# A change to a kernel

A Trainium2 kernel in raw Bass. Each change is traced through the code before it is run; then its result is given, and at the end why.

## The inputs

From the reference program:

~~~python
kernel_name = 'mk_gnn_ffn_d2_gnn_r8_99e1e2'
~~~

The reference program's inputs, by name, type and shape:

~~~text
x: float32 [1250, 512]
src: int32 [20000]
dst: int32 [20000]
L0_gnn_W: float32 [512, 1536]
L0_ffn_gate_w: float32 [512, 8]
L0_ffn_w1: float32 [8, 512, 256]
L0_ffn_w2: float32 [8, 256, 256]
L0_ffn_w3: float32 [8, 256, 512]
L0_ffn_n1: float32 [8, 256]
L0_ffn_n2: float32 [8, 256]
L1_gnn_W: float32 [512, 512]
L1_gnn_b: float32 [512]
L1_gnn_gamma: float32 [512]
L1_gnn_beta: float32 [512]
L1_ffn_w_gating: float32 [512, 6]
L1_ffn_gamma: float32 [512]
L1_ffn_w1: float32 [6, 512, 256]
L1_ffn_w2: float32 [6, 256, 512]
~~~

## The kernel

This version passes the check below. Parts that the changes do not touch are left out, as marked.

~~~python
from contextlib import ExitStack
import concourse.bass as bass
from concourse import mybir
F32 = mybir.dt.float32
BF16 = mybir.dt.bfloat16
I32 = mybir.dt.int32
U32 = mybir.dt.uint32
U16 = mybir.dt.uint16
ALU = mybir.AluOpType
ACT = mybir.ActivationFunctionType
X_AXIS = mybir.AxisListType.X
N, E = 1250, 20000
P, T = 125, 10
D, C = 512, 4
# ... lines 15 to 23 left out
TM = 128
E0, H0, K0 = 8, 256, 2
MT0 = (K0 * N + E0 * (TM - 1)) // TM
E1, H1 = 6, 256
MT1 = (N + E1 * (TM - 1)) // TM
LANES = 3
LN_EPS, RMS_EPS, GATE_EPS = 1e-5, 1e-6, 1e-9
assert E == EP * ET and N == P * T and MT0 % LANES == 0 and MT1 % LANES == 0
assert WIN * EP < 2 ** SHIFT and GEN_WIN * EP < 2 ** SHIFT and ET % GEN_WIN == 0
PIECES = ((0, 512), (512, 1024), (1024, N))
# ... lines 34 to 49 left out
def above_zero(eng, sem, value):
    if not (isinstance(value, int) and value <= 0):
        eng.wait_ge(sem, value)
def gnn_moe_kernel(nc, x, src, dst, L0_gnn_W, L0_ffn_gate_w, L0_ffn_w1, L0_ffn_w2, L0_ffn_w3,
                   L0_ffn_n1, L0_ffn_n2, L1_gnn_W, L1_gnn_b, L1_gnn_gamma, L1_gnn_beta,
                   L1_ffn_w_gating, L1_ffn_gamma, L1_ffn_w1, L1_ffn_w2, out):
    counts_d = nc.dram_tensor("counts_d", (N, N), F32).ap()
    logs_d = nc.dram_tensor("logs_d", (N, N), F32).ap()
    slots0_d = nc.dram_tensor("slots0_d", (MT0 * TM, D), F32).ap()
    slots1_d = nc.dram_tensor("slots1_d", (MT1 * TM, D), F32).ap()
    made0_d = nc.dram_tensor("made0_d", (MT0 * TM, D), F32).ap()
    made1_d = nc.dram_tensor("made1_d", (MT1 * TM, D), F32).ap()
    with ExitStack() as ctx:
# ... lines 63 to 66 left out
        X = sb("X", [P, T, D])
        XN = sb("XN", [P, T, D])
        XT = sb("XT", [128, C, N])
        R_W = sb("R_W", [128, 6144])
        R_B = sb("R_B", [128, 22500])
        R_A = sb("R_A", [128, 7680])
# ... lines 73 to 84 left out
        idx_f = R_B[0:80, 2500:3250].rearrange("p (k e) -> p k e", k=3)
        src_f = R_B[0:80, 3250:3500]
        upper = R_B[0:80, 3500:3750]
        span_diag = R_B[0:80, 3750:4070].rearrange("p (k q) -> p k q", k=4)
        span_tmp = R_B[0:T, 4100:4100 + 5 * ET].rearrange("p (k t) -> p k t", k=5)
        packed = R_A[0:P, 0:HALF].bitcast(I32)
        unpacked = R_A[0:P, 650:650 + N].bitcast(I32)
        CT = R_A[0:P, 1900:1900 + N]
        lnCT = R_A[0:P, 3150:3150 + N]
        penalty = R_A[0:P, 4400:4400 + N]
        stage = R_A[0:P, 5650:5650 + N].rearrange("p (i n) -> p i n", i=T)
        idxT = R_B[0:EP, 6300:6300 + 3 * ET].rearrange("p (k t) -> p k t", k=3)
        win = R_B[0:EP, 6800:6800 + 3 * GEN_WIN].rearrange("p (k t) -> p k t", k=3)
        zero_rows = R_B[:, 7000:7512]
        ln_stage = R_B[0:P, 12500:12500 + N].rearrange("p (i n) -> p i n", i=T)
        sumCT = R_B[0:P, 5000:5000 + N]
        W1E = R_B[:, 0:8192].rearrange("p (e n) -> p e n", e=E0)
        W2E = R_B[:, 8192:12288].rearrange("p (e n) -> p e n", e=E0)
        W3E = R_B[:, 14308:22500].rearrange("p (e n) -> p e n", e=E0)
        N1B = R_W[:, 0:2048]
        N2B = R_W[:, 2048:4096]
        WG = R_W[:, 4096:6144].rearrange("p (c n) -> p c n", c=C)
        def lane(off, n):
            return [R_A[:, 2560 * k + off:2560 * k + off + n] for k in range(LANES)]
        xs, xsT, act1, h1n, h2n, hT, ys = (lane(0, 512), lane(512, 512), lane(1024, 256), lane(1280, 256),
                                           lane(1536, 256), lane(1792, 256), lane(2048, 512))
        CS_A = XT[0:P, :, :]
        CS_B = XN[:, :, :].rearrange("p i d -> p (i d)")[:, 0:C * N].rearrange("p (i n) -> p i n", i=C)
        CS_C = R_B[0:P, 10000:10000 + (T - 2 * C) * N].rearrange("p (i n) -> p i n", i=T - 2 * C)
# ... lines 114 to 123 stand in the diff
        rows = [R_A[0:P, D * n:D * n + D] if n < 12 else R_B[0:P, D * (n - 12):D * (n - 12) + D]
                for n in range(K0 * T)]
        count_rows = [R_B[0:P, 14308 + N * k:14308 + N * k + N] for k in range(5)]
        ident = sb("ident", [128, 128])
        zeros_b = sb("zeros_b", [1, 640], BF16)
# ... lines 129 to 137 left out
        inv_in = sb("inv_in", [P, T])
        inv_out = sb("inv_out", [P, T])
# ... lines 140 to 142 left out
        stats = sb("stats", [128, T, 6])
        mv = sb("mv", [128, T, 2])
        rstd = sb("rstd", [128, T])
        half_pow = sb("half_pow", [128, T])
        before = sb("before", [128, 128])
        ones = sb("ones", [128, 128])
        gate_w = sb("gate_w", [128, C, 8])
        logits = R_A[0:P, 6900:6980].rearrange("p (a b) -> p a b", a=10)
        top = R_A[0:P, 6980:7060].rearrange("p (a b) -> p a b", a=10)
        top_i = R_A[0:P, 7060:7140].bitcast(U32).rearrange("p (a b) -> p a b", a=10)
        pick = R_A[0:P, 7140:7160].rearrange("p (a b) -> p a b", a=10)
        iota8 = sb("iota8", [P, 8])
        iotaT = sb("iotaT", [1, MT0])
        mask = R_A[0:P, 7160:7400].rearrange("p (a b c) -> p a b c", a=3, b=10)
        place = R_A[0:128, 7400:7480].rearrange("p (a b) -> p a b", a=10)
        cnt = sb("cnt", [128, 5, 8])
        cnt_i = sb("cnt_i", [128, 8], I32)
        owner = R_B[0:1, 12288:12288 + 8 * MT0].rearrange("p (t e) -> p t e", e=8)
        owner_f = sb("owner_f", [1, MT0])
        owner_i = sb("owner_i", [1, MT0], I32)
# ... lines 163 to 165 left out
        sq = [R_B[:, 12544 + H0 * k:12544 + H0 * k + H0] for k in range(LANES)]
        ssum = sb("ssum", [128, LANES])
        rms = sb("rms", [128, LANES])
        ps = ctx.enter_context(nc.psum_tensor("ps", [128, 8 * 512], F32))
        def bank(b, rows=128, cols=512, off=0):
            return ps[0:rows, 512 * b + off:512 * b + off + cols]
        normed = [XN[:, i, :] for i in range(T)]
        names = """x_in edges_in w_in wg_in consts zero_made zeros_out
# ... lines 174 to 176 left out
            ct_turned lnct_turned ct_moved lnct_moved counts_out
            dve_chain ln_stat ln_rstd xn_made xt_turned xt_moved v_turned v_moved
            qk_made qk_moved s_made z_made p_made p_turned pt_moved_a pt_moved_v o_made ot_moved ot_turned
            rden_made x_added x_stored
            gate_in w1e_in w2e_in w3e_in nrm_in log_made mask_made rank_made gen_fold
# ... lines 182 to 192 stand in the diff
        def S(n):
            return s[n]
        block = ctx.enter_context(nc.Block())
        count_rows_in = [sem(f"count_rows_in{k}") for k in range(5)]
# ... lines 197 to 204 stand in the diff
            sp.dma_start(raw_idx[:, 1, :], src.rearrange("(q e) -> q e", q=80)).then_inc(S("edges_in"), 16)
            sp.dma_start(X[:, :, :], x.rearrange("(i p) d -> p i d", p=P)).then_inc(S("x_in"), 16)
            sp.dma_start(Wqkv, L0_gnn_W.rearrange("(c p) n -> p c n", c=C)).then_inc(S("w_in"), 16)
            sp.dma_start(gate_w[:, :, :], L0_ffn_gate_w.rearrange("(c p) n -> p c n", c=C)).then_inc(S("gate_in"), 16)
            sp.wait_ge(S("zero_made"), 1)
            for d, n in ((slots0_d, MT0), (slots1_d, MT1)):
                sp.dma_start(d.rearrange("(t p) d -> p t d", p=TM),
                             zero_rows.unsqueeze(1).to_broadcast([TM, n, D])).then_inc(S("zeros_out"), 16)
            def store_counts(b):
                sp.wait_ge(S("ct_moved"), 3 * b + 3)
                sp.dma_start(counts_d[:, bass.ds(b * P, P)].rearrange("(i p) d -> p i d", p=P),
                             stage).then_inc(S("counts_out"), 16)
                sp.wait_ge(S("lnct_moved"), 3 * b + 3)
                sp.dma_start(logs_d[:, bass.ds(b * P, P)].rearrange("(i p) d -> p i d", p=P),
                             ln_stage).then_inc(S("logs_out"), 16)
# ... lines 220 to 225 left out
            sp.wait_ge(S("logs_out"), 16 * T)
# ... lines 227 to 229 left out
            for i in range(T):
                if i > 4:
                    sp.wait_ge(S("deg_out_made"), i - 4)
                sp.dma_start(count_rows[i % 5], counts_d[i * P:i * P + P, :]).then_inc(count_rows_in[i % 5], 16)
            load_logs(2)
            load_logs(3)
            sp.wait_ge(S("deg_out_made"), T)
# ... lines 237 to 242 left out
            for e in range(E0):
                sp.dma_start(W1E[:, e, :].rearrange("p (c n) -> p c n", c=C),
                             L0_ffn_w1[e].rearrange("(c p) n -> p c n", c=C)).then_inc(S("w1e_in"), 16)
# ... lines 246 to 250 left out
            sp.dma_start(WG, L1_gnn_W.rearrange("(c p) n -> p c n", c=C)).then_inc(S("wg_in"), 16)
            def mix_loads(slots, made, groups, ins, turned, outs, moved, meanwhile=None):
                def load(t, k, wait):
                    if wait is not None:
                        sp.wait_ge(turned, wait)
                    sp.dma_start(xs[k][:, :], slots[bass.ds(t * TM, TM), :]).then_inc(ins[k], 16)
                def store(t, k, g):
                    sp.wait_ge(moved, g * LANES + k + 1)
                    sp.dma_start(made[bass.ds(t * TM, TM), :], ys[k][:, :]).then_inc(outs[k], 16)
                for k in range(LANES):
                    load(k, k, None)
                with sp.Fori(0, groups - 1) as g:
                    for k in range(LANES):
                        load(g * LANES + LANES + k, k, g * LANES + k + 1)
                    for k in range(LANES):
                        store(g * LANES + k, k, g)
                if meanwhile is not None:
                    meanwhile()
                for k in range(LANES):
# ... lines 270 to 284 stand in the diff
            for e in range(E1):
                sp.dma_start(W1B[:, e, :].rearrange("p (c n) -> p c n", c=C),
                             L1_ffn_w1[e].rearrange("(c p) n -> p c n", c=C)).then_inc(S("w1b_in"), 16)
            sp.dma_start(GAM1, L1_ffn_gamma.partition_broadcast(128)).then_inc(S("gam_in"), 16)
# ... lines 289 to 300 stand in the diff
            sp.wait_ge(S("out_done"), 16 * T)
            sp.wait_ge(S("zeros_out"), 32)
        @block.tensor
        def _(pe):
            pe.wait_ge(S("consts"), 1)
            pe.wait_ge(S("idx_step"), 5)
            for k in range(3):
                for r in range(2):
                    ins = pe.transpose(bank(6, EP, 80, (2 * k + r) * 80), idx_f[:, k, EP * r:EP * r + EP],
                                       ident[0:80, 0:80])
# ... lines 311 to 315 left out
            for k in range(2):
                ins = pe.matmul(bank(7, 1, T, 320 + 16 * k), spans[:, 6 + k:7 + k], ident[0:T, 0:T],
# ... lines 318 to 347 left out
            def fast_block(b, buf, after):
                above_zero(pe, S("packed_out"), b - 1)
# ... lines 350 to 360 left out
            with pe.Else():
                pe.nop().then_inc(S("gen_free"), GROUP)
                def general_block(b):
                    for w in range(ET // GEN_WIN):
                        above_zero(pe, S("gen_step"), b * (ET // GEN_WIN) + w)
# ... lines 366 to 369 left out
                    general_block(b)
            pe.end_ifs()
            def route(i, n_exp):
                for c in range(C):
                    ins = pe.matmul(bank(2, P, n_exp, 8 * i), XT[:, c, i * P:i * P + P],
# ... lines 375 to 382 stand in the diff
                        ins = pe.transpose(bank(i % 2, 128, P, c * P), source[i][:, c * 128:c * 128 + 128],
                                           ident[0:P, 0:P])
                    ins.then_inc(S("xt_turned"), 1)
# ... lines 386 to 391 stand in the diff
            pe.wait_ge(S("xt_moved"), T)
            pe.wait_ge(S("lnct_moved"), 3 * T)
            n = 0
            for part in (1, 0):
                for j in range(4):
                    for q, (a, z) in enumerate(PIECES):
                        above_zero(pe, S("qk_moved"), n - 3)
                        for c in range(C):
                            w = part * D + j * 128
                            ins = pe.matmul(bank(2 + n % 4, 128, z - a), Wqkv[:, c, w:w + 128], XT[:, c, a:z],
                                            start=c == 0, stop=c == C - 1)
                        ins.then_inc(S("qk_made"), 1)
                        n += 1
            for i in range(T):
                above_zero(pe, S("v_moved"), i - 1)
                for c in range(C):
                    ins = pe.matmul(bank(i % 2, P), XT[:, c, i * P:i * P + P], Wqkv[:, c, 2 * D:3 * D],
                                    start=c == 0, stop=c == C - 1)
# ... lines 410 to 453 left out
            def turn_output(u):
# ... lines 455 to 457 left out
                pe.transpose(bank(4 + n % 3, P, 128), OT[u % 2], ident[:, :]).then_inc(S("ot_turned"), 1)
# ... lines 459 to 492 left out
            def mix0(g, guard):
# ... lines 494 to 496 left out
                for k in lanes_:
                    pe.wait_ge(xs_in[k], 16 * g + 16)
                    turn_lane(k, 2 * k, xs[k], C, S("xs_turned"))
                for k in lanes_:
# ... lines 501 to 503 left out
                    expert_product(k, 2 * k + 1, xsT[k], W1E, e[k], C, H0, S("h1_made"))
# ... lines 505 to 514 left out
                    pe.wait_ge(S("n2_made"), g * LANES + k + 1)
                    turn_lane(k, 2 * k, h2n[k], 2, S("h2_turned"))
                for k in lanes_:
                    pe.wait_ge(S("h2_moved"), g * LANES + k + 1)
                    expert_product(k, 2 * k + 1, hT[k], W3E, e[k], 2, D, S("y_made"))
            mix0(0, False)
# ... lines 521 to 553 stand in the diff
            pe.wait_ge(S("slot1_made"), 1)
            pe.wait_ge(S("w1b_in"), 16 * E1)
            pe.wait_ge(S("w2b_in"), 16 * E1)
            def mix1(g, guard):
                lanes_ = range(LANES)
# ... lines 559 to 565 stand in the diff
                    if guard:
                        pe.wait_ge(S("yy_moved"), g * LANES + k + 1 - LANES)
                    expert_product(k, 2 * k + 1, xsT[k], W1B, e[k], C, H1, S("hh_made"))
                for k in lanes_:
                    pe.wait_ge(S("gg_made"), g * LANES + k + 1)
                    turn_lane(k, 2 * k, act1[k], 2, S("gg_turned"))
                for k in lanes_:
                    pe.wait_ge(S("gg_moved"), g * LANES + k + 1)
                    expert_product(k, 2 * k + 1, hT[k], W2B, e[k], 2, D, S("yy_made"))
            mix1(0, False)
            with pe.Fori(1, MT1 // LANES) as g:
                mix1(g, True)
        @block.scalar
        def _(act):
            act.wait_ge(S("ctl_ready"), 1)
            all_hold = act.value_load(ctl[0:1, T:T + 1], min_val=0, max_val=1)
            def move_packed(b, buf):
                act.wait_ge(S("slots_free"), b * WIN + (WIN + GROUP))
                above_zero(act, S("unpacked_out"), b)
                act.activation(packed, ps[0:P, 1024 * buf:1024 * buf + HALF], ACT.Copy)\
                   .then_inc(S("packed_out"), 1)
            def counts_and_logs(b):
                act.wait_ge(S("unpacked_out"), b + 1)
                above_zero(act, S("lnct_turned"), 3 * b)
                act.activation(CT, unpacked, ACT.Copy, accum_out=deg_in[:, bass.ds(b, 1)])\
# ... lines 591 to 593 left out
                above_zero(act, S("counts_out"), b * 16)
                for q, (a, z) in enumerate(TPIECES):
                    act.wait_ge(S("ct_turned"), 3 * b + q + 1)
                    act.activation(stage[:, a:z, :],
                                   bank(4 + q, P, (z - a) * P).rearrange("p (i n) -> p i n", n=P), ACT.Copy)\
                       .then_inc(S("ct_moved"), 1)
                above_zero(act, S("logs_out"), b * 16)
                for q, (a, z) in enumerate(TPIECES):
                    act.wait_ge(S("lnct_turned"), 3 * b + q + 1)
                    act.activation(ln_stage[:, a:z, :],
                                   bank(4 + q, P, (z - a) * P).rearrange("p (i n) -> p i n", n=P), ACT.Copy)\
# ... lines 605 to 613 left out
                    move_packed(b + 1, 1)
                counts_and_logs(T - 1)
            with act.Else():
                counts_and_logs(0)
                with act.Fori(1, T) as b:
                    counts_and_logs(b)
# ... lines 620 to 631 stand in the diff
            for part in (1, 0):
                for j in range(4):
                    for q, (a, z) in enumerate(PIECES):
                        act.wait_ge(S("qk_made"), n + 1)
                        act.activation((KT if part else QT)[:, j, a:z], bank(2 + n % 4, 128, z - a), ACT.Copy,
                                       scale=1.0 if part else DH ** -0.5).then_inc(S("qk_moved"), 1)
# ... lines 638 to 643 left out
            def move_block(u, b):
                act.wait_ge(S("p_turned"), BLOCKS * u + b + 1)
                above_zero(act, S("o_made"), u - 1)
                act.activation(PT[u % 2][:, 4 * b:4 * b + 4, :],
                               bank(4 + RING_AT["block", u, b] % 3, P, 4 * P).rearrange("p (i n) -> p i n", n=P),
                               ACT.Copy).then_inc(S("pt_moved_a"), 1)
            def move_output(u):
                act.wait_ge(S("o_made"), u + 1)
                above_zero(act, S("ot_turned"), u - 1)
                act.activation(OT[u % 2], bank(7, 128, P), ACT.Copy).then_inc(S("ot_moved"), 1)
# ... lines 654 to 664 left out
            move_rows(T)
            act.wait_ge(S("gate_step"), 1)
            act.activation(gates[:, 0, :], gates[:, 0, :], ACT.Exp).then_inc(S("gate_exp"), 1)
            def mix0(g):
                lanes_ = range(LANES)
                for k in lanes_:
                    act.wait_ge(S("xs_turned"), g * LANES + k + 1)
                    act.activation(xsT[k], bank(2 * k), ACT.Copy).then_inc(S("xs_moved"), 1)
                for k in lanes_:
                    act.wait_ge(S("h1_made"), g * LANES + k + 1)
                    act.activation(act1[k], bank(2 * k + 1, TM, H0), ACT.Gelu).then_inc(S("g1_made"), 1)
                for k in lanes_:
                    act.wait_ge(S("h1_turned"), g * LANES + k + 1)
                    act.activation(hT[k], bank(2 * k, 128, 256), ACT.Copy).then_inc(S("h1_moved"), 1)
                for k in lanes_:
                    act.wait_ge(S("h2_made"), g * LANES + k + 1)
                    act.activation(act1[k], bank(2 * k + 1, TM, H0), ACT.Gelu).then_inc(S("g2_made"), 1)
                for k in lanes_:
                    act.wait_ge(S("h2_turned"), g * LANES + k + 1)
# ... lines 684 to 701 stand in the diff
                lanes_ = range(LANES)
                for k in lanes_:
                    act.wait_ge(S("z_turned"), g * LANES + k + 1)
                    act.activation(xsT[k], bank(2 * k), ACT.Copy).then_inc(S("z_moved"), 1)
                for k in lanes_:
                    act.wait_ge(S("hh_made"), g * LANES + k + 1)
                    act.activation(act1[k], bank(2 * k + 1, TM, H1), ACT.Gelu).then_inc(S("gg_made"), 1)
                for k in lanes_:
                    act.wait_ge(S("gg_turned"), g * LANES + k + 1)
                    act.activation(hT[k], bank(2 * k, 128, 256), ACT.Copy).then_inc(S("gg_moved"), 1)
            with act.Fori(0, MT1 // LANES) as g:
                mix1(g)
        @block.gpsimd
        def _(pool):
            c = [0]
            def link(ins):
                c[0] += 1
                ins.then_inc(S("pool_chain"), 1)
                pool.wait_ge(S("pool_chain"), c[0])
            pool.memset(zero_rows, 0.0).then_inc(S("zero_made"), 1)
            pool.memset(ident[:, :], 0.0)
            pool.memset(ones[:, :], 1.0)
            pool.memset(half_pow[:, :], -0.5)
# ... lines 725 to 740 left out
            def rstd_all(waited, n, eps, made):
                pool.wait_ge(waited, n)
                link(pool.tensor_scalar(rstd[0:P, :], mv[0:P, :, 1], 1.0, eps, ALU.mult, ALU.add))
                pool.tensor_tensor(rstd[0:P, :], rstd[0:P, :], half_pow[0:P, :], ALU.pow).then_inc(made, 1)
# ... lines 745 to 748 left out
            pool.wait_ge(S("xn_made"), 2 * T)
            for k in range(K0):
                for i in range(T):
                    pool.indirect_dma_start(slots0_d, bass.IndirectOffsetOnAxis(ap=slot[:, k, i:i + 1], axis=0),
                                            XN[:, i, :], None).then_inc(S("rows_out"), 16)
            pool.wait_ge(S("deg_out_made"), T)
            link(pool.tensor_scalar(inv_in[:, :], deg_in[:, :], 1.0, None, ALU.max))
            link(pool.tensor_scalar(inv_out[:, :], deg_out[:, :], 1.0, None, ALU.max))
            pool.tensor_tensor(inv_in[:, :], inv_in[:, :], half_pow[0:P, :], ALU.pow)
            pool.tensor_tensor(inv_out[:, :], inv_out[:, :], half_pow[0:P, :], ALU.pow).then_inc(S("degi_made"), 1)
            def inverse_rms(n, step, made, k):
                pool.wait_ge(step, n)
                pool.tensor_tensor(rms[:, k:k + 1], ssum[:, k:k + 1], half_pow[:, 0:1], ALU.pow).then_inc(made, 1)
            with pool.Fori(0, MT0 // LANES) as g:
# ... lines 763 to 766 left out
            for k in range(LANES):
                pool.wait_ge(y_out[k], 16 * (MT0 // LANES))
            pool.wait_ge(S("y_made"), MT0)
            def rstd_tile(waited, n, i, scale, made):
                r = rstd[0:P, i:i + 1]
                pool.wait_ge(waited, n)
                link(pool.tensor_scalar(r, mv[0:P, i, 1:2], 1.0, LN_EPS, ALU.mult, ALU.add))
                if scale is None:
                    pool.tensor_tensor(r, r, half_pow[0:P, 0:1], ALU.pow).then_inc(made, 1)
                else:
                    link(pool.tensor_tensor(r, r, half_pow[0:P, 0:1], ALU.pow))
                    pool.tensor_tensor(r, r, scale, ALU.mult).then_inc(made, 1)
            for i in range(T + 4):
                if i > 3:
                    n = i - 4
                    rstd_tile(S("ln_stat"), 2 * T + n + 1, n, inv_out[:, n:n + 1], S("ln_rstd"))
                for k in range(K0 if i < T else 0):
                    pool.indirect_dma_start(rows[K0 * i + k], None, made0_d,
# ... lines 785 to 805 stand in the diff
                                        bass.IndirectOffsetOnAxis(ap=slot[:, 0, i:i + 1], axis=0))\
                    .then_inc(rows_in[i], 16)
        @block.vector
        def _(dve):
            c = [0]
            def link(ins):
                c[0] += 1
                ins.then_inc(S("dve_chain"), 1)
                dve.wait_ge(S("dve_chain"), c[0])
# ... lines 815 to 820 left out
            dve.scalar_tensor_tensor(idx_f[:, 1, :], upper, -float(HALF), src_f, ALU.mult, ALU.add)\
               .then_inc(S("idx_step"), 1)
            dve.tensor_scalar(idx_f[:, 2, :], upper, float(2 ** SHIFT - 1), 1.0, ALU.mult, ALU.add)\
# ... lines 824 to 829 left out
            for k in range(4):
                dve.tensor_scalar(span_diag[:, k, :], ident[0:80, 0:80], bounds[:, k:k + 1], None, ALU.mult)\
# ... lines 832 to 855 left out
            def row_stats(source, i):
                link(dve.bn_stats(stats[0:P, i, :], source[:, i, :]))
                dve.bn_aggr(mv[0:P, i, :], stats[0:P, i, :]).then_inc(S("ln_stat"), 1)
# ... lines 859 to 861 left out
            def layer_norm_rows(n, source, scale=None):
                dve.wait_ge(S("ln_rstd"), n)
                for i in range(T):
                    if scale is None:
                        dve.tensor_scalar(XN[:, i, :], source[:, i, :], mv[0:P, i, 0:1], rstd[0:P, i:i + 1],
                                          ALU.subtract, ALU.mult).then_inc(S("xn_made"), 1)
# ... lines 868 to 882 left out
            def floor_one(b):
                dve.wait_ge(S("ct_made"), b + 1)
                dve.tensor_scalar(lnCT, CT, 1.0, None, ALU.max).then_inc(S("max_made"), 1)
                dve.tensor_scalar(penalty, CT, 0.5, NEG, ALU.is_lt, ALU.mult).then_inc(S("pen_made"), 1)
            def log_counts(b):
                dve.wait_ge(S("ln_made"), b + 1)
                dve.wait_ge(S("pen_made"), b + 1)
                dve.tensor_tensor(lnCT, lnCT, penalty, ALU.add).then_inc(S("lnct_made"), 1)
            def hot_group(g0, w0, hot, free):
                for k in range(GROUP):
                    dve.wait_ge(free, g0 + k + 1)
                    dve.tensor_scalar(oh_dst[:, k, :], iota_dst, win[:, 0, w0 + k:w0 + k + 1], None, ALU.is_equal)
                    dve.tensor_scalar(oh_src[:, k, :], iota_src, win[:, 1, w0 + k:w0 + k + 1],
                                      win[:, 2, w0 + k:w0 + k + 1], ALU.is_equal, ALU.mult).then_inc(hot, 1)
# ... lines 897 to 921 left out
            with dve.Else():
                NW = ET // GEN_WIN
                with dve.Fori(0, T) as b:
                    for w in range(NW):
# ... lines 926 to 940 left out
                        else:
                            dve.tensor_tensor(sumCT, sumCT, unpacked, ALU.add).then_inc(S("gen_fold"), 1)
# ... lines 943 to 951 left out
            for i in range(T):
# ... lines 953 to 955 left out
                dve.tensor_copy(XN[:, i, :], bank(i % 2, P)).then_inc(S("v_moved"), 1)
# ... lines 957 to 979 left out
            def inverse_den(u):
# ... lines 981 to 985 left out
                dve.scalar_tensor_tensor(rden[:, two], neg_max[:, two], -0.1 * NEG, rden[:, two],
                                         ALU.is_lt, ALU.mult).then_inc(S("rden_made"), 1)
            def add_output(u):
# ... lines 989 to 992 left out
                for h in range(2):
                    xa = X[:, i, (2 * j + h) * DH:(2 * j + h) * DH + DH]
                    dve.scalar_tensor_tensor(xa, bank(4 + n % 3, P, DH, h * DH),
                                             rden[:, 2 * (u % 2) + h:2 * (u % 2) + h + 1], xa,
                                             ALU.mult, ALU.add).then_inc(S("x_added"), 1)
            def out_degree(i):
                dve.wait_ge(count_rows_in[i % 5], 16 * (i // 5) + 16)
                dve.tensor_reduce(deg_out[:, i:i + 1], count_rows[i % 5], X_AXIS, ALU.add)\
                   .then_inc(S("deg_out_made"), 1)
# ... lines 1002 to 1039 left out
            dve.tensor_tensor(gates[:, 0, :], top[:, :, 1], top[:, :, 0], ALU.subtract).then_inc(S("gate_step"), 1)
# ... lines 1041 to 1081 left out
            def mix0(g):
# ... lines 1083 to 1093 left out
                for k in lanes_:
                    n = g * LANES + k + 1
                    dve.wait_ge(S("rms_made"), n)
                    dve.scalar_tensor_tensor(h1n[k], act1[k], rms[:, k:k + 1], N1B[:, bass.ds(e[k] * H0, H0)],
                                             ALU.mult, ALU.mult).then_inc(S("n1_made"), 1)
# ... lines 1099 to 1106 left out
                for k in lanes_:
                    n = g * LANES + k + 1
                    dve.wait_ge(S("rms2_made"), n)
                    dve.scalar_tensor_tensor(h2n[k], act1[k], rms[:, k:k + 1], N2B[:, bass.ds(e[k] * H0, H0)],
                                             ALU.mult, ALU.mult).then_inc(S("h2_scaled"), 1)
                    dve.wait_ge(S("h2_scaled"), n)
                    dve.tensor_tensor(h2n[k], h2n[k], h1n[k], ALU.add).then_inc(S("n2_made"), 1)
                for k in lanes_:
                    n = g * LANES + k + 1
                    dve.wait_ge(S("y_made"), n)
                    above_zero(dve, y_out[k], g * 16)
                    dve.tensor_copy(ys[k], bank(2 * k + 1)).then_inc(S("y_moved"), 1)
            mix0(0)
            with dve.Fori(1, MT0 // LANES) as g:
                mix0(g)
            def add_rows(i, n, gate, nth):
                dve.scalar_tensor_tensor(X[:, i, :], rows[n], gate, X[:, i, :],
                                         ALU.mult, ALU.add).then_inc(S("rows_added"), 1)
                dve.wait_ge(S("rows_added"), nth)
            def rows_over_root(i):
                dve.wait_ge(S("ln_rstd"), 2 + i + 1)
                dve.tensor_scalar(HS[i], X[:, i, :], mv[0:P, i, 0:1], rstd[0:P, i:i + 1],
                                  ALU.subtract, ALU.mult).then_inc(S("hs_made"), 1)
            for i in range(T):
                dve.wait_ge(rows_in[i], 16 * K0)
                for k in range(K0):
                    add_rows(i, K0 * i + k, gates[:, 2 + k, i:i + 1], K0 * i + k + 1)
                row_stats(X, i)
                if i:
                    rows_over_root(i - 1)
# ... lines 1137 to 1184 stand in the diff
               .then_inc(S("g1_step"), 1)
            dve.wait_ge(S("g1_step"), 1)
            two_best()
            link(dve.tensor_copy(pick[:, :, :], top_i[:, :, 0:2]))
            dve.tensor_tensor(mask[:, 0, :, :], iota_b, pick[:, :, 0:1].to_broadcast([P, T, 8]),
                              ALU.is_equal).then_inc(S("log1_top"), 1)
            dve.tensor_tensor(logits[:, :, 0:E1], logits[:, :, 0:E1], top[:, :, 0:1].to_broadcast([P, T, E1]),
                              ALU.subtract).then_inc(S("g1_step"), 1)
            link(dve.tensor_tensor(gates[:, 1, :], top[:, :, 1], top[:, :, 0], ALU.subtract))
            dve.tensor_copy(logits[:, :, 6:7], gates[:, 1, :].unsqueeze(2)).then_inc(S("g1_step"), 1)
            dve.wait_ge(S("g1_exp"), 1)
            link(dve.tensor_reduce(gates[:, 0, :], logits[:, :, 0:E1], X_AXIS, ALU.add))
            link(dve.reciprocal(gates[:, 2, :], gates[:, 0, :]))
            dve.wait_ge(S("log1_top"), 1)
            link(dve.tensor_scalar(mask[:, 1, :, :], mask[:, 0, :, :], -1.0, 1.0, ALU.mult, ALU.add))
            link(dve.tensor_tensor(mask[:, 1, :, 0:E1], mask[:, 1, :, 0:E1], logits[:, :, 0:E1], ALU.mult))
            link(dve.tensor_reduce(gates[:, 1, :], mask[:, 1, :, 0:E1], X_AXIS, ALU.max))
            link(dve.tensor_tensor(gates[:, 1, :], gates[:, 1, :], gates[:, 2, :], ALU.mult))
            link(dve.tensor_tensor(gates[:, 1, :], gates[:, 1, :], gates[:, 2, :], ALU.add))
            link(dve.tensor_scalar(gates[:, 1, :], gates[:, 1, :], GATE_EPS, None, ALU.add))
            link(dve.reciprocal(gates[:, 3, :], gates[:, 1, :]))
            link(dve.tensor_tensor(gates[:, 0, :], gates[:, 2, :], gates[:, 3, :], ALU.mult))
            dve.wait_ge(S("rank1_made"), 1)
            slots_of([mask[:, 0, :, :]], MT1, E1, S("slot1_made"))
# ... lines 1209 to 1215 stand in the diff
                mix1(g)
            for i in range(T):
                dve.wait_ge(rows_in[i], 16 * (K0 + 1))
                add_rows(i, i, gates[:, 0, i:i + 1], K0 * T + i + 1)
                dve.nop().then_inc(S("x_stored"), 1)
# ... lines 1221 to 1223 left out
_OUTS = [((N, D), "float32")]
# ... lines 1225 to 1241 left out
~~~

## The check

Each version is built for the chip and then run in the instruction-level simulator with its race detector on. The run must end, and the outputs must be finite and agree with the reference within bounds. A version can fail by a data race, a semaphore race, a deadlock, NaN or inf, wrong values, a read of memory that it has not written, or a refusal by the build. The simulator fills memory that was never written with NaN and refuses most reads of bytes that still belong to an earlier tile. The race detector takes semaphore waits and drains, with what follows from them, as order. Queue order serves between TensorE's matmuls and transposes, except in the row-tile case below; on another engine it does not order a compute instruction's write after an earlier compute instruction's read, whatever the distance. It also counts as data races, when nothing orders them, two engines on one PSUM bank and 32-partition quadrant, reads included; two matmuls from different row tiles of one tiling mode into one bank and quadrant; and two Pool instructions in which different Q7 cores both read or both write the same 16 partitions, the cores being counted from each operand's start partition. A wait on an engine's compute instruction covers its earlier compute instructions. Most reads of SBUF or PSUM bytes last written under another tensor's name are refused, padding included.

## Change 1, to the kernel above

~~~diff
--- before.py
+++ after.py
@@ -114,10 +114,9 @@
         counts_of = [part[:, i, :] for part, n in ((CS_A, C), (CS_B, C), (CS_C, T - 2 * C)) for i in range(n)]
         HS = [R_B[0:P, 12544 + D * i:12544 + D * i + D] for i in range(T)]
         BIAS, GAMMA, BETA = (R_B[:, 6144 + 512 * k:6656 + 512 * k] for k in range(3))
-        AGG = [R_A[0:P, 512 * k:512 * k + 512] for k in range(2)]
-        AGT = [R_A[:, 1024 + 512 * k:1536 + 512 * k].rearrange("p (c n) -> p c n", c=C) for k in range(2)]
-        HG = [R_A[0:P, 2048 + 512 * k:2560 + 512 * k] for k in range(2)]
-        XM = [R_W[0:P, D * i:D * i + D] for i in range(8)] + [R_A[0:P, 3072 + D * k:3072 + D * k + D] for k in range(2)]
+        AGT = R_A[:, 0:C * N].rearrange("p (c n) -> p c n", c=C)
+        HG = [R_B[0:P, 18688 + D * k:18688 + D * k + D] for k in range(3)]
+        XM = [R_W[0:P, D * i:D * i + D] for i in range(8)] + [R_B[0:P, 20224 + D * k:20224 + D * k + D] for k in range(2)]
         W1B = R_B[:, 0:6144].rearrange("p (e n) -> p e n", e=E1)
         GAM1 = R_B[:, 7680:8192]
         W2B = R_B[:, 12544:18688].rearrange("p (e n) -> p e n", e=E1)
@@ -182,11 +181,11 @@
             slot_made gate_step gate_exp rows_out xs_in0 xs_in1 xs_in2 xs_turned xs_moved h1_made g1_made
             ss_made rms_step rms_made n1_made h1_turned h1_moved h2_made g2_made ss2_made rms2_step
             rms2_made h2_scaled n2_made h2_turned h2_moved y_made y_moved y_out0 y_out1 y_out2
-            counts_in logs_out vec_in hs_made agg_made agg_moved agg_turned agt_moved hg_made hg_biased
+            counts_in0 counts_in1 counts_in2 logs_out vec_in hs_made agg_made agt_moved hg_made hg_biased
             hg_stat hg_rstd hg_shift hg_gelu
-            gate1_in w1b_in w2b_in gam_in log1_made g1_step g1_exp rank1_made deg_out_made
-            log1_top slot1_made rows1_out z_in0 z_in1 z_in2 z_turned z_moved hh_made gg_made gg_turned
-            gg_moved yy_made yy_moved yy_out0 yy_out1 yy_out2
+            unit_rms xg_made gate1_in w1b_in w2b_in gam_in log1_made g1_step g1_exp rank1_made deg_out_made
+            log1_top slot1_made rows1_out z_turned z_moved hh_made gg_made gg_turned
+            gg_moved yy_made yy_moved
             out_done pool_chain rows_added degi_made"""
         s = {n: sem(n) for n in names.split()}
         rows_in = [sem(f"rows_in{k}") for k in range(T)]
@@ -197,8 +196,7 @@
         logs_in = [sem("logs_in0"), sem("logs_in1")]
         xs_in = [s["xs_in0"], s["xs_in1"], s["xs_in2"]]
         y_out = [s["y_out0"], s["y_out1"], s["y_out2"]]
-        z_in = [s["z_in0"], s["z_in1"], s["z_in2"]]
-        yy_out = [s["yy_out0"], s["yy_out1"], s["yy_out2"]]
+        G0 = MT0 // LANES
         @block.sync
         def _(sp):
             sp.dma_start(raw_idx[:, 0, :], dst.rearrange("(q e) -> q e", q=80)).then_inc(S("edges_in"), 16)
@@ -270,15 +268,15 @@
                     store((groups - 1) * LANES + k, k, groups - 1)
             sp.wait_ge(S("log_made"), 1)
             sp.wait_ge(S("counts_out"), 16 * T)
-            sp.dma_start(CS_A, counts_d[0:C * P, :].rearrange("(i p) d -> p i d", p=P)).then_inc(S("counts_in"), 16)
+            sp.dma_start(CS_A, counts_d[0:C * P, :].rearrange("(i p) d -> p i d", p=P)).then_inc(S("counts_in0"), 16)
             sp.wait_ge(S("rows_out"), 16 * K0 * T)
             def load_counts():
                 sp.dma_start(CS_B, counts_d[C * P:2 * C * P, :].rearrange("(i p) d -> p i d", p=P))\
-                  .then_inc(S("counts_in"), 16)
+                  .then_inc(S("counts_in1"), 16)
             mix_loads(slots0_d, made0_d, MT0 // LANES, xs_in, S("xs_turned"), y_out, S("y_moved"), load_counts)
             sp.wait_ge(S("y_made"), MT0)
-            sp.wait_ge(rows_in[T // 2], 16 * K0)
-            sp.dma_start(CS_C, counts_d[2 * C * P:N, :].rearrange("(i p) d -> p i d", p=P)).then_inc(S("counts_in"), 16)
+            sp.wait_ge(rows_in[T - 1], 16 * K0)
+            sp.dma_start(CS_C, counts_d[2 * C * P:N, :].rearrange("(i p) d -> p i d", p=P)).then_inc(S("counts_in2"), 16)
             for v, dest in ((L1_gnn_b, BIAS), (L1_gnn_gamma, GAMMA), (L1_gnn_beta, BETA)):
                 sp.dma_start(dest, v.partition_broadcast(128)).then_inc(S("vec_in"), 16)
             sp.wait_ge(S("agg_made"), 1)
@@ -289,12 +287,12 @@
             sp.wait_ge(S("log_made"), 1)
             sp.dma_start(gate_w[:, :, 0:E1], L1_ffn_w_gating.rearrange("(c p) n -> p c n", c=C))\
               .then_inc(S("gate1_in"), 16)
-            sp.wait_ge(S("agg_made"), T)
+            sp.wait_ge(S("agg_made"), 3 * C)
             for e in range(E1):
                 sp.dma_start(W2B[:, e, :].rearrange("p (c n) -> p c n", c=2),
                              L1_ffn_w2[e].rearrange("(c p) n -> p c n", c=2)).then_inc(S("w2b_in"), 16)
             sp.wait_ge(S("rows1_out"), 16 * T)
-            mix_loads(slots1_d, made1_d, MT1 // LANES, z_in, S("z_turned"), yy_out, S("yy_moved"))
+            mix_loads(slots1_d, made1_d, MT1 // LANES, xs_in, S("z_turned"), y_out, S("yy_moved"))
             for i in range(T):
                 sp.wait_ge(S("x_stored"), i + 1)
                 sp.dma_start(out[P * i:P * i + P, :], X[:, i, :]).then_inc(S("out_done"), 16)
@@ -375,8 +373,8 @@
                                     gate_w[:, c, 0:n_exp], start=c == 0, stop=c == C - 1,
                                     skip_group_check=True)
                 return ins
-            def turn_rows(made0, n0, source, n_exp=0):
-                for i in range(T):
+            def row_turner(made0, n0, source, n_exp=0):
+                def turn_row(i):
                     pe.wait_ge(S("xn_made"), made0 + i + 1)
                     above_zero(pe, S("xt_moved"), n0 + i - 1 if i > 1 else n0)
                     for c in range(C):
@@ -386,6 +384,11 @@
                     if n_exp and i:
                         pe.wait_ge(S("xt_moved"), n0 + i)
                         route(i - 1, n_exp)
+                return turn_row
+            def turn_rows(made0, n0, source, n_exp=0):
+                turn_row = row_turner(made0, n0, source, n_exp)
+                for i in range(T):
+                    turn_row(i)
             pe.wait_ge(S("w_in"), 16)
             pe.wait_ge(S("packed_out"), T)
             turn_rows(0, 0, normed)
@@ -521,33 +524,43 @@
             with pe.Fori(1, MT0 // LANES) as g:
                 mix0(g, True)
             pe.wait_ge(S("y_moved"), MT0)
-            pe.wait_ge(S("counts_in"), 48)
-            pe.wait_ge(S("hs_made"), T)
+            def aggregate(i, c, piece, b):
+                a, z = piece
+                return pe.matmul(bank(b, 128, z - a), HS[i][:, c * 128:c * 128 + 128], counts_of[i][:, a:z],
+                                 start=i == 0, stop=i == T - 1)
+            for i in range(T):
+                pe.wait_ge(S("hs_made"), i + 1)
+                if i % C == 0:
+                    pe.wait_ge(S(f"counts_in{i // C}"), 16)
+                for n in range(2):
+                    for c in range(C):
+                        ins = aggregate(i, c, PIECES[n], C * n + c)
+                        if i == T - 1:
+                            ins.then_inc(S("agg_made"), 1)
+            def aggregate_rest(c):
+                pe.wait_ge(S("agt_moved"), c + 1)
+                for i in range(T):
+                    ins = aggregate(i, c, PIECES[2], c)
+                ins.then_inc(S("agg_made"), 1)
+            def project(j):
+                pe.wait_ge(S("agt_moved"), C + 1 + j if j < 4 else 2 * C if j < 8 else 3 * C)
+                above_zero(pe, S("hg_biased"), j - 3)
+                for c in range(C):
+                    ins = pe.matmul(bank(4 + j % 4, P), AGT[:, c, j * P:j * P + P], WG[:, c, :],
+                                    start=c == 0, stop=c == C - 1)
+                ins.then_inc(S("hg_made"), 1)
             pe.wait_ge(S("wg_in"), 16)
-            def project(j):
-                b = j % 2
-                pe.wait_ge(S("agg_moved"), j + 1)
-                above_zero(pe, S("agt_moved"), j - 1)
-                for c in range(C):
-                    ins = pe.transpose(bank(2 + b, 128, P, c * P), AGG[b][:, c * 128:c * 128 + 128],
-                                       ident[0:P, 0:P])
-                ins.then_inc(S("agg_turned"), 1)
-                pe.wait_ge(S("agt_moved"), j + 1)
-                above_zero(pe, S("hg_biased"), j - 1)
-                for c in range(C):
-                    ins = pe.matmul(bank(4 + b, P), AGT[b][:, c, 0:P], WG[:, c, :], start=c == 0, stop=c == C - 1)
-                ins.then_inc(S("hg_made"), 1)
-            for j in range(T):
-                above_zero(pe, S("agg_moved"), j - 1)
-                for i in range(T):
-                    ins = pe.matmul(bank(j % 2, P), counts_of[i][:, j * P:j * P + P], HS[i],
-                                    start=i == 0, stop=i == T - 1)
-                ins.then_inc(S("agg_made"), 1)
-                if j:
-                    project(j - 1)
-            project(T - 1)
+            project(0)
+            for j in range(1, 5):
+                project(j)
+                aggregate_rest(j - 1)
             pe.wait_ge(S("gate1_in"), 16)
-            turn_rows(2 * T, 2 * T, XM, E1)
+            turn_next = row_turner(2 * T, 2 * T, XM, E1)
+            for j in range(5, T):
+                project(j)
+                turn_next(j - 5)
+            for j in range(T - 5, T):
+                turn_next(j)
             pe.wait_ge(S("xt_moved"), 3 * T)
             route(T - 1, E1).then_inc(S("log1_made"), 1)
             rank(S("log1_top"), 1, mask[:, 0, :, :].rearrange("p i e -> p (i e)"), S("rank1_made"))
@@ -559,7 +572,7 @@
                 e = [pe.value_load(owner_i[0:1, bass.ds(g * LANES + k, 1)], min_val=0, max_val=E1 - 1)
                      for k in lanes_]
                 for k in lanes_:
-                    pe.wait_ge(z_in[k], 16 * g + 16)
+                    pe.wait_ge(xs_in[k], 16 * g + (16 * G0 + 16))
                     turn_lane(k, 2 * k, xs[k], C, S("z_turned"))
                 for k in lanes_:
                     pe.wait_ge(S("z_moved"), g * LANES + k + 1)
@@ -620,12 +633,17 @@
                 act.wait_ge(S("gen_free"), T * ET + GROUP)
                 act.nop().then_inc(S("packed_out"), T)
             act.end_ifs()
-            def move_rows(n0):
-                for i in range(T):
+            def row_mover(n0):
+                def move_row(i):
                     act.wait_ge(S("xt_turned"), n0 + i + 1)
                     act.activation(XT[:, :, i * P:i * P + P],
                                    bank(i % 2, 128, C * P).rearrange("p (c n) -> p c n", c=C), ACT.Copy)\
                        .then_inc(S("xt_moved"), 1)
+                return move_row
+            def move_rows(n0):
+                move_row = row_mover(n0)
+                for i in range(T):
+                    move_row(i)
             move_rows(0)
             act.wait_ge(S("zeros_out"), 32)
             n = 0
@@ -684,18 +702,28 @@
                     act.activation(hT[k], bank(2 * k, 128, 256), ACT.Copy).then_inc(S("h2_moved"), 1)
             with act.Fori(0, MT0 // LANES) as g:
                 mix0(g)
+            def move_aggregate(n, c):
+                a, z = PIECES[n]
+                act.wait_ge(S("agg_made"), C * n + c + 1)
+                if n == 0 and c == 0:
+                    act.wait_ge(S("hs_made"), T)
+                act.activation(AGT[:, c, a:z], bank(C * n + c if n < 2 else c, 128, z - a), ACT.Copy)\
+                   .then_inc(S("agt_moved"), 1)
+            def hidden_gelu(j):
+                act.wait_ge(S("hg_shift"), j + 1)
+                act.activation(HG[j % 3], HG[j % 3], ACT.Gelu).then_inc(S("hg_gelu"), 1)
+            for n in range(2):
+                for c in range(C):
+                    move_aggregate(n, c)
+            move_next = row_mover(2 * T)
             for j in range(T):
-                b = j % 2
-                act.wait_ge(S("agg_turned"), j + 1)
-                act.activation(AGT[b][:, :, 0:P],
-                               bank(2 + b, 128, C * P).rearrange("p (c n) -> p c n", c=C), ACT.Copy)\
-                   .then_inc(S("agt_moved"), 1)
-                if j:
-                    act.wait_ge(S("hg_shift"), j)
-                    act.activation(HG[1 - b], HG[1 - b], ACT.Gelu).then_inc(S("hg_gelu"), 1)
-            act.wait_ge(S("hg_shift"), T)
-            act.activation(HG[1], HG[1], ACT.Gelu).then_inc(S("hg_gelu"), 1)
-            move_rows(2 * T)
+                hidden_gelu(j)
+                if j < C:
+                    move_aggregate(2, j)
+                if j > 4:
+                    move_next(j - 5)
+            for j in range(T - 5, T):
+                move_next(j)
             act.wait_ge(S("g1_step"), 3)
             act.activation(logits[:, :, 0:E1], logits[:, :, 0:E1], ACT.Exp).then_inc(S("g1_exp"), 1)
             def mix1(g):
@@ -785,21 +813,25 @@
                                             bass.IndirectOffsetOnAxis(ap=slot[:, k, i:i + 1], axis=0))\
                         .then_inc(rows_in[i], 16)
             def next_norms(j):
-                rstd_tile(S("ln_stat"), 3 * T + 2 * j + 1, j, None, S("ln_rstd"))
-                rstd_tile(S("ln_stat"), 3 * T + 2 * j + 2, j, None, S("ln_rstd"))
+                rstd_tile(S("ln_stat"), 3 * T + j + 1, j, None, S("ln_rstd"))
+                r, q = rstd[0:P, j:j + 1], inv_out[:, j:j + 1]
+                pool.wait_ge(S("ln_rstd"), 2 + T + j + 1)
+                link(pool.tensor_tensor(q, mv[0:P, j, 1:2], r, ALU.mult))
+                link(pool.tensor_tensor(q, q, r, ALU.mult))
+                link(pool.tensor_scalar(q, q, 1.0, LN_EPS, ALU.mult, ALU.add))
+                pool.tensor_tensor(q, q, half_pow[0:P, 0:1], ALU.pow).then_inc(S("unit_rms"), 1)
             for j in range(T):
-                if j > 1:
-                    next_norms(j - 2)
                 rstd_tile(S("hg_stat"), j + 1, j, None, S("hg_rstd"))
-            next_norms(T - 2)
+                if j:
+                    next_norms(j - 1)
             next_norms(T - 1)
             pool.wait_ge(S("slot1_made"), 1)
-            pool.wait_ge(S("xn_made"), 4 * T)
+            pool.wait_ge(S("xg_made"), T)
             for i in range(T):
                 pool.indirect_dma_start(slots1_d, bass.IndirectOffsetOnAxis(ap=slot[:, 0, i:i + 1], axis=0),
                                         XN[:, i, :], None).then_inc(S("rows1_out"), 16)
             for k in range(LANES):
-                pool.wait_ge(yy_out[k], 16 * (MT1 // LANES))
+                pool.wait_ge(y_out[k], 16 * (G0 + MT1 // LANES))
             pool.wait_ge(S("yy_made"), MT1)
             for i in range(T):
                 pool.indirect_dma_start(rows[i], None, made1_d,
@@ -1137,48 +1169,49 @@
             rows_over_root(T - 1)
             dve.wait_ge(S("degi_made"), 1)
             dve.wait_ge(S("vec_in"), 48)
-            def finish(j):
-                b = j % 2
+            def add_bias(j):
                 dve.wait_ge(S("hg_made"), j + 1)
-                dve.tensor_tensor(HG[b], bank(4 + b, P), BIAS[0:P, :], ALU.add).then_inc(S("hg_biased"), 1)
+                dve.scalar_tensor_tensor(HG[j % 3], bank(4 + j % 4, P), inv_in[:, j:j + 1], BIAS[0:P, :],
+                                         ALU.mult, ALU.add).then_inc(S("hg_biased"), 1)
                 dve.wait_ge(S("hg_biased"), j + 1)
-                link(dve.bn_stats(stats[0:P, j, :], HG[b]))
+                link(dve.bn_stats(stats[0:P, j, :], HG[j % 3]))
                 dve.bn_aggr(mv[0:P, j, :], stats[0:P, j, :]).then_inc(S("hg_stat"), 1)
+            def scale_shift(j):
                 dve.wait_ge(S("hg_stat"), j + 1)
+                link(dve.scalar_tensor_tensor(HG[j % 3], HG[j % 3], mv[0:P, j, 0:1], GAMMA[0:P, :],
+                                              ALU.subtract, ALU.mult))
                 dve.wait_ge(S("hg_rstd"), j + 1)
-                link(dve.tensor_scalar(HG[b], HG[b], mv[0:P, j, 0:1], rstd[0:P, j:j + 1], ALU.subtract, ALU.mult))
-                link(dve.tensor_tensor(HG[b], HG[b], GAMMA[0:P, :], ALU.mult))
-                dve.tensor_tensor(HG[b], HG[b], BETA[0:P, :], ALU.add).then_inc(S("hg_shift"), 1)
+                dve.scalar_tensor_tensor(HG[j % 3], HG[j % 3], rstd[0:P, j:j + 1], BETA[0:P, :],
+                                         ALU.mult, ALU.add).then_inc(S("hg_shift"), 1)
             def add_layer(j):
                 dve.wait_ge(S("hg_gelu"), j + 1)
-                link(dve.tensor_tensor(X[:, j, :], X[:, j, :], HG[j % 2], ALU.add))
+                link(dve.tensor_tensor(X[:, j, :], X[:, j, :], HG[j % 3], ALU.add))
                 row_stats(X, j)
-                dve.wait_ge(S("ln_rstd"), 2 + T + 2 * j + 1)
+            def unit_rows(j):
+                dve.wait_ge(S("ln_rstd"), 2 + T + j + 1)
                 dve.tensor_scalar(XM[j], X[:, j, :], mv[0:P, j, 0:1], rstd[0:P, j:j + 1],
                                   ALU.subtract, ALU.mult).then_inc(S("xn_made"), 1)
+            def scaled_rows(j):
+                dve.wait_ge(S("unit_rms"), j + 1)
                 dve.wait_ge(S("xn_made"), 2 * T + j + 1)
-                link(dve.bn_stats(stats[0:P, j, :], XM[j]))
-                dve.bn_aggr(mv[0:P, j, :], stats[0:P, j, :]).then_inc(S("ln_stat"), 1)
-            for j in range(T):
-                dve.wait_ge(S("agg_made"), j + 1)
-                above_zero(dve, S("agg_turned"), j - 1)
-                dve.tensor_scalar(AGG[j % 2], bank(j % 2, P), inv_in[:, j:j + 1], None, ALU.mult)\
-                   .then_inc(S("agg_moved"), 1)
-                if j:
-                    if j > 2:
-                        add_layer(j - 3)
-                    finish(j - 1)
-            add_layer(T - 3)
-            finish(T - 1)
-            add_layer(T - 2)
-            add_layer(T - 1)
-            dve.wait_ge(S("agg_made"), T)
-            dve.wait_ge(S("ln_rstd"), 2 + 3 * T)
-            dve.wait_ge(S("gam_in"), 16)
-            for i in range(T):
-                link(dve.tensor_scalar(XN[:, i, :], XM[i], mv[0:P, i, 0:1], rstd[0:P, i:i + 1],
-                                       ALU.subtract, ALU.mult))
-                dve.tensor_tensor(XN[:, i, :], XN[:, i, :], GAM1[0:P, :], ALU.mult).then_inc(S("xn_made"), 1)
+                if j == 0:
+                    dve.wait_ge(S("agg_made"), 3 * C)
+                    dve.wait_ge(S("gam_in"), 16)
+                dve.scalar_tensor_tensor(XN[:, j, :], XM[j], inv_out[:, j:j + 1], GAM1[0:P, :],
+                                         ALU.mult, ALU.mult).then_inc(S("xg_made"), 1)
+            for j in range(T + 2):
+                if j < T:
+                    add_bias(j)
+                if j > 1:
+                    unit_rows(j - 2)
+                if j < T:
+                    scale_shift(j)
+                if 1 <= j <= T:
+                    add_layer(j - 1)
+                if j > 4:
+                    scaled_rows(j - 5)
+            for j in range(T - 3, T):
+                scaled_rows(j)
             dve.wait_ge(S("log1_made"), 1)
             link(dve.memset(logits[:, :, :], -3.0e38))
             dve.tensor_copy(logits[:, :, 0:E1], bank(2, P, 8 * T).rearrange("p (i e) -> p i e", e=8)[:, :, 0:E1])\
@@ -1209,7 +1242,7 @@
             def mix1(g):
                 for k in range(LANES):
                     dve.wait_ge(S("yy_made"), g * LANES + k + 1)
-                    above_zero(dve, yy_out[k], g * 16)
+                    dve.wait_ge(y_out[k], g * 16 + 16 * G0)
                     dve.tensor_copy(ys[k], bank(2 * k + 1)).then_inc(S("yy_moved"), 1)
             mix1(0)
             with dve.Fori(1, MT1 // LANES) as g:
~~~

### Trace

1. Hunks in order.
- Buffers: `AGT` becomes R_A[:, 0:5000], `HG` is a ring of 3 at R_B 18688:20224, XM 8 and 9 go to R_B 20224:21248, and `AGG` goes away.
- Names: `counts_in0..2`, `unit_rms` and `xg_made` are new. `agg_moved`, `agg_turned`, `z_in*` and `yy_out*` are removed. G0 = MT0 // LANES.
- SP: split count loads, CS_C waits `rows_in[T - 1]`, W2B waits `agg_made` 3*C, and mix 1 reuses `xs_in` and `y_out`.
- PE: `row_turner`; aggregation into banks 0..7, then banks 0..3 again; `project` into banks 4..7; turns of XM interleaved into banks 0 and 1.
- PE mix1: the `xs_in` wait has offset 16*G0+16.
- ACT: `row_mover`, `move_aggregate`, `hidden_gelu`, interleaved.
- Pool: new `next_norms` writing inv_out, a wait on `xg_made`, and y_out totals.
- DVE: split stages, and the y_out wait in mix1.

2. Space. All views lie in existing R_A (7680) and R_B (22500). AGT ends at 5000, below logits at 6900. XM ends at 21248. No growth.

3. Does writing AGT overrun `rows` (R_A 0:6144), which DVE reads? `move_aggregate(0, 0)` has `act.wait_ge(S("hs_made"), T)`. The tenth `hs_made` follows every `add_rows`, each waited on by `rows_added`. The mix-0 lane readers precede the gathers, which wait on y_out and `y_made`. Closed.

4. HG and XM 8/9 overlap W3E. The last W3E read precedes PE's `hg_made`, which `add_bias` waits for. W2B (12544:18688) overlaps HS up to 17664. SP waits `agg_made` 12, and the increments are 8 (i == 9, n in 0..1, c in 0..3) plus 4 from `aggregate_rest`. HG begins at 18688, so nothing is shared. W1B is loaded after `agg_made` 1, which needs PE's wait on `hs_made` 10, so rows in R_B 0:4096 are finished.

5. Aggregation values. `aggregate(i, c, ...)` takes HS[i] [125,128] as stationary and counts [125,512] as moving, giving agg transposed [128, 512]. There is one group per bank, with start at i == 0 only, so no group clears another's bits. i = 0, 4, 8 wait on counts_in0, 1, 2. Widths are 512, 512 and 226. Scaling by inv_in after the product is the same algebra. The unit norm uses var*r*r + eps, the mean square of a row of mean nearly zero.

6. Projection data. j = 0..3 reads columns up to 500 and waits agt_moved 5..8, which also frees bank 4+j after `move_aggregate(1, j)`. j = 4..7 reads up to 1000 and waits 8. j = 8, 9 waits 12. Bank reuse at j = 4 waits hg_biased 1, and at j = 9 it waits 6. Correct.

7. `aggregate_rest(c)` rewrites bank c after agt_moved c+1, when piece 0 has been read. ACT reads it again in `move_aggregate(2, c)`, after agg_made 9+c. Correct on that side.

8. Who frees banks 0 and 1 for the turns? `turn_next(0)` writes `bank(i % 2, 128, P, c * P)` = bank 0, all quadrants. The ACT read in question is `move_aggregate(2, 0)`, on `bank(c)` = bank 0, incrementing agt_moved to 9. PE's waits from `project(0)` on, before the transpose, are:
- `aggregate_rest`: agt_moved at most 4.
- `project(0..5)`: agt_moved at most 8, hg_biased at most 2.
- gate1_in.
- in turn_row: xn_made 21 and, for i = 0, `above_zero(..., n0)` = xt_moved 20, reached in layer 0.
None names agt_moved 9.

9. Does xn_made 21 imply it? It comes from `unit_rows(0)` at DVE j = 2. Before that on DVE come add_bias(0), scale_shift(0), add_bias(1), scale_shift(1), add_layer(0) and add_bias(2). Only add_layer(0) waits on ACT for layer 1 work: `hg_gelu` 1. ACT's order is `hidden_gelu(0)`, then `move_aggregate(2, 0)`, then `hidden_gelu(1)`. So hg_gelu 1 is posted before the bank 0 read. hg_gelu 2 would cover the read, but it is first awaited in add_layer(1), after unit_rows(0). Pool's ln_rstd 13 rests on ln_stat 31, again add_layer(0). The gate1 load waits on log_made and agg_made 1, with no ACT read of piece 2. Nothing orders the read before the write.

10. `turn_next(1)` on bank 1: xn_made 22 comes from unit_rows(1), after add_layer(1) and hg_gelu 2. `move_aggregate(2, 1)` comes after that gelu. Its transposes precede the `xt_moved` n0+1 wait in that row. The same hole exists for bank 1. `turn_next(1)`, before `route(0)`, and `turn_next(2)` wait xt_moved 21, which ACT posts after all the moves, so bank 2 for `route(0)` and later turns are covered.

11. The transpose is a PE write and `move_aggregate` an ACT read of the same bank and quadrants. The Trainium skill's PSUM page calls for a semaphore guard by bank and quadrant between two engines and describes a collision as an error. Here the accesses are also write after read on the same bytes.

12. Liveness. PE project(5), turn(0), project(6), turn(1) with xt_moved 21: ACT posts that after gelu(5), which needs project(5) only. At the end, turn(5) waits xt_moved 25, after gelu(9), and project(9) is issued. unit_rows(9) runs at DVE j = 11. Pool's next_norms(j-1) follows rstd_tile(j), while DVE add_layer(j-1) follows scale_shift(j). No cycle.

13. Remaining places. XT is overwritten by `move_next` after ACT waited agg_made 12, so CS_A is finished. XN is written after agg_made 12. HG[j % 3] is rewritten at j after add_layer(j-3), linked at iteration j-2. inv_out's last read is covered by the ln_rstd wait. mix 1: xs_in waits 160 for g = 0 over 9*16 = 144, and y_out waits 144. Both consistent.

14. Weighing. No refusal, deadlock or wrong value was found. The fault is the unordered pair on banks 0 and 1: the transposes of `turn_next(0)` and `turn_next(1)` against ACT's reads in `move_aggregate(2, 0)` and `(2, 1)`. In likely timing the reads finish early, but a detector that goes by waits should report it. The forecast is a data race on PSUM.

Verdict before the run: it fails with a data race (chance of passing: 9 in 100).

### Result

The version failed with a data race.

~~~text
PsumBankConflict: PSUM bank conflict (core 0): PE WRITE(ps) and the earlier Activation READ(ps) both use PSUM bank 0, partitions 0-31, and nothing orders them: the earlier instruction is Activation instruction #520 and engine PE is only synchronized with Activation instructions through #519.
Prior Instruction I-6860 : ACT Activation wait:S[agg_made]>=9 out=[dt.float32@R_A_set+1024:[[7680, 128], [1, 226]]] in=[dt.float32@ps_set:[[4096, 128], [1, 226]], 0, 1, 0] func=ActivationFunctionType.Copy  update:S[agt_moved]++1
Current Instruction I-5323 :  PE Matmult wait:S[xt_moved]>=20 out=[dt.float32@ps_set:[[4096, 128], [1, 125]]] in=[dt.float32@ident_set:[[128, 125], [1, 125]], dt.float32@R_W_set:[[6144, 125], [1, 128]]] start_tensor_calc=True stop_tensor_calc=True is_transpose=True tile_size=(128, 128) tile_position=(0, 0) 
~~~

## Trying a fix

Steps 8 to 10 already found this. The PE write I-5323, waiting on `xt_moved` 20, is `turn_next(0)` on bank 0; Activation instruction #520, I-6860 waiting on `agg_made` 9, is `move_aggregate(2, 0)`. PE needs `agt_moved` 9 there, and 10 before `turn_next(1)` on bank 1.

~~~diff
--- before.py
+++ after.py
@@ -559,4 +559,6 @@
             for j in range(5, T):
                 project(j)
+                if j < 7:
+                    pe.wait_ge(S("agt_moved"), 2 * C + j - 4)
                 turn_next(j - 5)
             for j in range(T - 5, T):
~~~

At j = 5 and 6 the new waits ask for 9 and 10, the increments of the reads of banks 0 and 1. Bank 2 stays covered by `xt_moved` 21 before `route(0)`. No cycle arises: those reads follow `hidden_gelu(0)` and `hidden_gelu(1)`, which need only early projections, and `aggregate_rest` is already issued. All `agt_moved` increments come from ACT in order. What remains is a later fault, in mix 1 or left-out lines, that this one hid. Chance of passing: 84 in 100.

The patched version passed the check.

The patched version passed, so the two waits together are enough in the simulator; it was not run on a chip. The run showed no later fault, in mix 1 or in the left-out lines, that this one had hidden. The hunk cures the fault: `2 * C + j - 4` gives 9 and 10, exactly the posts that follow ACT's last aggregate reads of banks 0 and 1. It asks for no later read, and the interleaved turns all stay. Neither wait was run without the other. The printed code shows no other place to mend.

## Why change 1 failed

The deciding rule, from the check, is that only semaphore waits and drains, with what follows from them, order the two engines. Before the change `turn_rows` ran after `project(T - 1)`, whose wait for `agg_moved` 10 covered the last reads of banks 0 and 1. The Trainium skill's PSUM page reports wrong data and an error for a TensorE write against a ScalarE read. A chip is exposed when the two overlap, and also when the write lands before the read, since they share bytes; how often either happens was not measured.

The trace in hindsight. The forecast was right, and by the real cause. Steps 8 and 9 decided it, and their counts hold on a recount: `ln_stat` 31, `ln_rstd` 13, `agt_moved` 4 + 4 + 1 = 9 for the read of bank 0. The failing run settles the bank 0 pair. The bank 1 pair of step 10 follows from the code but is not in the message; the patched version covers it with a wait of its own. The pass also agrees with step 12 on liveness and with the value and buffer checks of steps 3 to 7 and 13, in the simulator only. Step 14's remark that the reads likely finish early is a guess about timing, not run.

To carry over. When a phase that reuses PSUM banks is interleaved with the one before it, check for each reused bank that the new writer waits for the last read, either by that read's own semaphore value or through a chain of waits that starts at it or at a later compute instruction or drain of the reading engine. Follow each indirect wait to the exact instruction on the reading engine, since it may stop one short.
